# A change to a kernel

A Trainium2 kernel in raw Bass. Each change is traced through the code before it is run; then its result is given, and at the end why.

## The inputs

From the reference program:

~~~python
kernel_name = 'mk_perceiver_d2_seqx_r4_086a09'
~~~

The reference program's inputs, by name, type and shape:

~~~text
x: float32 [4, 256, 256]
ctx_1024: float32 [4, 4096, 256]
_lenS2: int32 [4]
L0_xattn_ln_gamma: float32 [256]
L0_xattn_ln_beta: float32 [256]
L0_xattn_w_q: float32 [256, 1024]
L0_xattn_w_kv: float32 [256, 2048]
L0_xattn_w_out: float32 [1024, 256]
L0_xattn_b_out: float32 [256]
L0_xattn_gate: float32 [1]
L0_attn_w_qkv: float32 [256, 768]
L0_attn_b_qkv: float32 [768]
L0_attn_w_out: float32 [256, 256]
L0_attn_b_out: float32 [256]
L0_ffn_w1s: float32 [256, 1024]
L0_ffn_w2s: float32 [256, 1024]
L0_ffn_w3s: float32 [1024, 256]
L0_ffn_W1: float32 [8, 256, 1024]
L0_ffn_W2: float32 [8, 256, 1024]
L0_ffn_W3: float32 [8, 1024, 256]
L0_ffn_Wg: float32 [256, 8]
L1_xattn_Wq: float32 [256, 256]
L1_xattn_Wk: float32 [256, 256]
L1_xattn_Wv: float32 [256, 256]
L1_xattn_Wo: float32 [256, 256]
L1_attn_W_qkv: float32 [256, 768]
L1_attn_W_proj: float32 [256, 256]
L1_attn_b_proj: float32 [256]
L1_attn_lambda_q1: float32 [8]
L1_attn_lambda_k1: float32 [8]
L1_attn_lambda_q2: float32 [8]
L1_attn_lambda_k2: float32 [8]
L1_attn_subln_w: float32 [16]
L1_ffn_gate_w: float32 [32, 256]
L1_ffn_e_bias: float32 [32]
L1_ffn_up_w: float32 [32, 128, 256]
L1_ffn_down_w: float32 [32, 256, 128]
L1_ffn_shared_up_w: float32 [512, 256]
L1_ffn_shared_down_w: float32 [256, 512]
~~~

## The kernel

This version passes the check below. Parts that the changes do not touch are left out, as marked.

~~~python
from contextlib import ExitStack
import numpy as np
import concourse.bass as bass
from concourse import mybir
F32 = mybir.dt.float32
F32R = mybir.dt.float32r
I32 = mybir.dt.int32
ALU = mybir.AluOpType
ACT = mybir.ActivationFunctionType
AX = mybir.AxisListType
P = 128
B = 4
SQ = 256
SK = 4096
D = 256
KD = D // P
TOK = B * SQ
NT = TOK // P
EPS = 1e-5
class Scope:
# ... lines 21 to 26 left out
    def sem(self, name, ahead=0):
        handle = self.nc.alloc_semaphore(name=f"{self.prefix}_{name}")
        if self.start + ahead:
            self.nc.gpsimd.sem_inc(handle, self.start + ahead)
        return handle
def normalize_and_transpose(nc, name, x, xT, ident, affine=None, twice=False):
    with nc.cleanup_on_exit(), ExitStack() as stack:
# ... lines 34 to 59 left out
        def _(dve):
# ... lines 61 to 65 left out
            for n in range(norms):
# ... lines 67 to 77 left out
                last = n == norms - 1
# ... lines 79 to 85 left out
                if last and affine is not None:
                    dve.wait_ge(affine_in, 32)
                    for t in range(NT):
                        step(dve.tensor_tensor(xn[:, t, :], xn[:, t, :], gb[:, 0, :], ALU.mult))
                        dve.tensor_tensor(xn[:, t, :], xn[:, t, :], gb[:, 1, :], ALU.add).then_inc(xn_ready, 1)
# ... lines 91 to 108 left out
def project_queries(nc, name, w, xT, inner, scale, q_high, q_low):
    blocks = inner // P
    halves = TOK // 512
    with nc.cleanup_on_exit(), ExitStack() as stack:
        s = Scope(nc, stack, name)
        wq = s.sb("wq", [P, KD, inner])
        high = [s.sb(f"high{i}", [P, 512], F32R) for i in range(2)]
        low = [s.sb(f"low{i}", [P, 512], F32R) for i in range(2)]
# ... lines 117 to 128 left out
        def _(sp):
            sp.dma_start(wq[:, :, :], w.rearrange("(k p) n -> p k n", p=P)).then_inc(w_in, 16)
            for n, (m, h) in enumerate(units):
                rows, cols = slice(m * P, (m + 1) * P), slice(h * 512, (h + 1) * 512)
                sp.wait_ge(high_ready, n + 1)
                sp.dma_start(q_high[rows, cols], high[n % 2][:, :].bitcast(F32)).then_inc(high_out[n % 2], 16)
                sp.wait_ge(low_ready, n + 1)
                sp.dma_start(q_low[rows, cols], low[n % 2][:, :].bitcast(F32)).then_inc(low_out[n % 2], 16)
# ... lines 137 to 150 left out
        def _(act):
            for n in range(len(units)):
# ... lines 153 to 159 left out
                act.activation(high[n % 2][:, :], qs[n % 2][:, :], ACT.Copy).then_inc(high_ready, 1)
        @block.vector
        def _(dve):
            for n in range(len(units)):
# ... lines 164 to 166 left out
                dve.tensor_tensor(low[n % 2][:, :], qs[n % 2][:, :], high[n % 2][:, :].bitcast(F32),
                                  ALU.subtract).then_inc(low_ready, 1)
PAIRS = 8
CH = SK // P
# ... lines 171 to 177 stand in the diff
    SLOTS = 4
    HB = CH // 2
    SUMS = CH - 1
    with nc.cleanup_on_exit(), ExitStack() as stack:
        s = Scope(nc, stack, "wa", 1)
        land = [s.sb(f"land{i}", [P, KD, 512]) for i in range(2)]
        stage = [s.sb(f"stage{i}", [P, 2, KD, 512], F32R) for i in range(2)]
        ctx = [s.sb(f"ctx{i}", [P, 2, KD, 512], F32R) for i in range(SLOTS)]
        k_land = s.sb("k_land", [P, KD, P])
        v_land = s.sb("v_land", [P, KD, 2 * P])
        w_k = [s.sb(f"w_k{i}", [P, 2, KD, P], F32R) for i in range(2)]
        w_v = s.sb("w_v", [P, 2, KD, 2 * P], F32R)
        keys = [s.sb(f"keys{h}", [P, SK], F32R) for h in range(2)]
        keys_one = [s.sb(f"keys_one{h}", [P, SK], F32R) for h in range(2)]
# ... lines 192 to 197 stand in the diff
        mrow = s.sb("mrow", [P, 4])
        msplit = s.sb("msplit", [P, 4, 2], F32R)
        o_raw = s.sb("o_raw", [P, SQ])
        rden = s.sb("rden", [P, SQ])
        o_sb = s.sb("o_sb", [P, SQ])
        ps_s = [s.ps(f"ps_s{i}", [P, 512]) for i in range(2)]
        ps_m = s.ps("ps_m", [P, 2, 512])
        ps_k = s.ps("ps_k", [P, 512])
        ps_v = [s.ps(f"ps_v{i}", [P, 2, 2 * P]) for i in range(2)]
        ps_o = s.ps("ps_o", [P, 512])
        land_in = [s.sem(f"land_in{i}") for i in range(2)]
        stored = [s.sem(f"stored{i}") for i in range(2)]
# ... lines 210 to 217 stand in the diff
        s_ready, exp_done, pv_done, summed = (s.sem(n) for n in ("s_ready", "exp_done", "pv_done", "summed"))
        m_done, m_taken, m_link, msplit_ready = (s.sem(n) for n in ("m_done", "m_taken", "m_link", "msplit_ready"))
        mT_done, mrow_ready = s.sem("mT_done"), s.sem("mrow_ready")
        den_done, rden_ready, o_copied, o_ready = (s.sem(n) for n in ("den_done", "rden_ready", "o_copied", "o_ready"))
# ... lines 222 to 224 left out
        def schedule(fori, start, body, end):
            start()
            body(0, 0, settle=False)
            body(0, 1)
            with fori(1, 12) as j:
                body(j, 0)
                body(j, 1)
            with fori(12, 15) as j:
                body(j, 0, produce=False)
                body(j, 1, produce=False)
            body(15, 0, produce=False, more=False)
            body(15, 1, produce=False, prepare=False)
# ... lines 237 to 251 stand in the diff
                    sp.dma_start(qh[slot][half * DH:(half + 1) * DH, :, :].bitcast(F32),
                                 q_high[rows, cols].rearrange("(h d) n -> d h n", h=2)).then_inc(q_in, 16)
                for h in range(2):
                    sp.dma_start(ql[slot][h * DH:(h + 1) * DH, h, :].bitcast(F32),
                                 q_low[bass.ds(i * P + h * DH, DH), cols]).then_inc(q_in, 16)
# ... lines 257 to 267 left out
            def stream(b, k):
                sp.dma_start(ctx[k % SLOTS][:, :, :, :].rearrange("p a k n -> p (a k n)").bitcast(F32),
                             ctx_split[bass.ds((b * CG + k) * P, P), :]).then_inc(ctx_in[k % SLOTS], 16)
            def start():
                sp.wait_ge(fixed, 1 + 4)
# ... lines 273 to 280 stand in the diff
                    if k + 2 < CG:
                        fetch(0, k + 2, k + 2, k % 2)
                    arrived(0, k, k // 2 + 1)
                    if k >= SLOTS:
# ... lines 285 to 291 stand in the diff
                g = a + 1
                turn = wrap and late == 1
                if late == 0 and more:
                    value_weights(j + 1, 0 if wrap else jj + 1)
                if produce:
                    fetch(b + 1, 2 * jj + late, CG + a, late)
                for k in range(CG if prepare else 0):
                    if k < SLOTS and late == 0:
                        sp.wait_ge(vproj_done, 1 + j * HB + 2 * (k + SLOTS) + 2)
                    elif k < SLOTS:
                        sp.wait_ge(kproj_done, 1 + a * CG + k + SLOTS + 1)
                    elif late == 1 and k > SLOTS:
                        sp.wait_ge(vproj_done, 1 + (j + 1) * HB + 2 * (k - SLOTS) + 2)
                    else:
                        sp.wait_ge(kproj_done, 1 + g * CG + k - SLOTS + 1)
                    if turn and k in (0, 1, CG - 1):
                        arrived(b + 1, k, CG // 2 if k != 1 else CG // 2 - 1)
                    stream(b + 1 if turn else b, k)
                    if k == 2:
# ... lines 311 to 317 stand in the diff
                        if settle:
                            leave(a - 1)
                if not prepare:
                    leave(a - 1)
            def body(b, jj, wrap, **how):
                half_body(b, jj, 0, wrap, **how)
                half_body(b, jj, 1, wrap, **how)
            def leave(a):
# ... lines 326 to 332 stand in the diff
            body(0, 3, True)
            with sp.Fori(1, 3) as b:
                with sp.Fori(0, 3) as jj:
                    body(b, jj, False)
                body(b, 3, True)
            with sp.Fori(0, 3) as jj:
                body(3, jj, False, produce=False)
            half_body(3, 3, 0, True, produce=False, more=False)
            half_body(3, 3, 1, True, produce=False, prepare=False)
            leave(G - 1)
# ... lines 343 to 348 stand in the diff
                for h in range(2):
                    out = ps_s[c % 2][:, h * SQ:(h + 1) * SQ]
                    pe.matmul(out, keys[h][:, cols], qh[slot][:, h, :], start=True, stop=False)
                    ins = pe.matmul(out, keys_one[h][:, cols], ql[slot][:, h, :], start=False, stop=True)
                ins.then_inc(s_ready, 1)
            def weigh(a, j, slot, m):
                pe.wait_ge(exp_done, 1 + a * CH + 2 * m + 2)
                pe.wait_ge(v_ready, 1 + j * HB + m + 1)
                if m == 0:
                    pe.wait_ge(o_copied, 1 + a)
                for c in (2 * m, 2 * m + 1):
                    for h in range(2):
                        col = slot * P + h * DH
                        ins = pe.matmul(ps_o[h * DH:(h + 1) * DH, 0:SQ], values[:, c, col:col + DH],
                                        probs[:, c % R, h * SQ:(h + 1) * SQ], start=(c == 0), stop=(c == CH - 1))
# ... lines 364 to 371 stand in the diff
                    for part, of in ((0, 0), (0, 1), (1, 0)):
                        ins = pe.matmul(ps_k[:, :], w_k[slot][:, part, c, :], ctx[k % SLOTS][:, of, c, :],
                                        start=(n == 0), stop=(n == 3 * KD - 1))
                        n += 1
# ... lines 376 to 383 stand in the diff
                    cols = slice((hb % 2 * 2 + i) * P, (hb % 2 * 2 + i + 1) * P)
                    n = 0
                    for c in range(KD):
                        for part, of in ((0, 0), (1, 0), (0, 1)):
                            ins = pe.matmul(ps_v[hb % 2][:, i, :], ctx[k % SLOTS][:, of, c, cols], w_v[:, part, c, :],
                                            start=(n == 0), stop=(n == 3 * KD - 1))
                            n += 1
                ins.then_inc(vproj_done, 1)
            def maximum(g, slot, k, half):
                if k == 0 and half == 0:
                    pe.wait_ge(q_in, 1 + g * 64 + 64)
                    pe.wait_ge(mrow_ready, 1 + g * 2)
                if half == 0:
                    pe.wait_ge(kh_ready, 1 + (g * CG + k) * 2 + 2)
                pe.wait_ge(m_taken, 1 + (g * CG + k) * 2 + half)
                for h in range(2):
                    r = slice(h * DH, (h + 1) * DH)
                    ins = pe.matmul(ps_m[:, h, :], qh[slot][r, h, half * P:(half + 1) * P], keys[h][r, k * 512:(k + 1) * 512],
                                    start=True, stop=True)
                ins.then_inc(m_done, 1)
            def turn_maximum(g):
                pe.wait_ge(msplit_ready, 1 + g + 1)
                for h in range(2):
                    base = DH * (1 - h)
                    for half in range(2):
                        ins = pe.matmul(ps_m[base:base + 2, 0, half * P:(half + 1) * P], msplit[:, 2 * half + h, :].bitcast(F32),
                                        ident[:, :], start=True, stop=True)
# ... lines 411 to 421 stand in the diff
                for k in range(CG):
                    project_keys(0, 0, k)
                    project_values(0, 2 * k)
                    project_values(0, 2 * k + 1)
                    if k:
                        maximum(0, 0, k - 1, 0)
                        maximum(0, 0, k - 1, 1)
                maximum(0, 0, CG - 1, 0)
                maximum(0, 0, CG - 1, 1)
                turn_maximum(0)
            def body(j, late, produce=True, settle=True, prepare=True, more=True):
                a = 2 * j + late
                g, slot, other = a + 1, late, 1 - late
# ... lines 435 to 437 left out
                for k in range(CG):
# ... lines 439 to 446 left out
                    if prepare and k == 1 and settle:
                        pe.wait_ge(rden_ready, 1 + a)
                    if prepare and k:
                        maximum(g, other, k - 1, 0)
                    scores(a, slot, 4 * k + 2)
# ... lines 452 to 472 stand in the diff
                act.wait_ge(land_in[i], 1 + 16 * (n // 2 + 1))
                act.wait_ge(stored[i], 1 + 16 * (n // 2))
                act.activation(stage[i][:, 0, :, :], land[i][:, :, :], ACT.Copy).then_inc(high_ready, 1)
            def take_keys(g, k):
                act.wait_ge(kproj_done, 1 + g * CG + (k + 1))
                cols = slice(k * 512, (k + 1) * 512)
                for h in range(2):
                    r = slice(h * DH, (h + 1) * DH)
                    act.activation(keys[h][r, cols], ps_k[r, :], ACT.Copy).then_inc(kh_ready, 1)
                for h in range(2):
# ... lines 483 to 493 stand in the diff
                act.activation(probs[:, c % R, :], ps_s[c % 2][:, :], ACT.Exp).then_inc(exp_done, 1)
            def take_maximum(g, slot):
                act.wait_ge(mT_done, 1 + g + 1)
                for h in range(2):
                    base = DH * (1 - h)
                    act.activation(ql[slot][base:base + 2, h, :], ps_m[base:base + 2, 0, 0:SQ], ACT.Copy).then_inc(mrow_ready, 1)
            def start():
                for n in range(3):
                    split(n, n % 2)
                for k in range(CG):
                    take_keys(0, k)
# ... lines 505 to 516 stand in the diff
                        take_keys(g, k)
                if prepare:
                    take_maximum(g, 1 - late)
            schedule(act.Fori, start, body, lambda: None)
        @block.vector
        def _(dve):
            def split_low(n, i):
# ... lines 524 to 544 stand in the diff
            def take_low(g, k):
                for h in range(2):
                    hi, lo = slice(h * DH, (h + 1) * DH), slice((1 - h) * DH, (2 - h) * DH)
                    dve.wait_ge(kh_ready, 1 + (g * CG + k) * 2 + (h + 1))
                    dve.tensor_tensor(keys[h][lo, k * 512:(k + 1) * 512], ps_k[hi, :],
                                      keys[h][hi, k * 512:(k + 1) * 512].bitcast(F32),
                                      ALU.subtract).then_inc(kl_ready, 1)
            def take_values(q, hb, old):
                dve.wait_ge(vproj_done, 1 + q * HB + hb + 1)
                if old:
                    dve.wait_ge(pv_done, 1 + (2 * q - 1) * HB + hb + 1)
                dve.tensor_copy(values[:, 2 * hb:2 * hb + 2, :], ps_v[hb % 2][:, :, :]).then_inc(v_ready, 1)
            def finish_maximum(g):
                dve.wait_ge(m_taken, 1 + g * (2 * CG) + 2 * CG)
# ... lines 559 to 563 left out
                dve.scalar_tensor_tensor(msplit[:, :, 1], mrow[:, :], -1.0, msplit[:, :, 0].bitcast(F32),
                                         ALU.mult, ALU.subtract).then_inc(msplit_ready, 1)
            def copy_out(a):
# ... lines 567 to 572 stand in the diff
                dve.wait_ge(rden_ready, 1 + a + 1)
                dve.wait_ge(o_copied, 1 + a + 1)
                dve.wait_ge(o_stored, 1 + 16 * a)
                dve.tensor_tensor(o_sb[:, :], o_raw[:, :], rden[:, :], ALU.mult).then_inc(o_ready, 1)
            def start():
                for i in range(2):
                    dve.memset(ql[i][:, :, :].bitcast(F32), 0.0).then_inc(fixed, 1)
# ... lines 580 to 587 stand in the diff
                    take_low(0, k)
                    take_values(0, 2 * k, False)
                    take_values(0, 2 * k + 1, False)
                    if k:
                        take_maximum(0, k - 1, 0)
# ... lines 593 to 600 stand in the diff
            def body(j, late, produce=True, settle=True, prepare=True, more=True):
                a = 2 * j + late
                g = a + 1
                if settle:
                    divide(a - 1)
                for k in range(CG):
# ... lines 607 to 613 left out
                    if prepare:
                        take_low(g, k)
                    if prepare and late and k >= 1:
# ... lines 617 to 626 stand in the diff
                        take_values(j + 1, HB - 2, True)
                    take_maximum(g, CG - 1, 1)
                    finish_maximum(g)
# ... lines 630 to 634 left out
        def _(pool):
            def add(a, c, first):
                pool.wait_ge(exp_done, 1 + a * CH + c + 1)
                if c == 1:
                    if not first:
                        pool.wait_ge(den_done, 1 + a)
                    pool.tensor_tensor(acc[:, :], probs[:, 0, :], probs[:, 1, :], ALU.add).then_inc(summed, 1)
# ... lines 642 to 651 stand in the diff
    with nc.cleanup_on_exit(), ExitStack() as stack:
        s = Scope(nc, stack, name)
        w_sb = s.sb("w_sb", [P, blocks, D])
# ... lines 655 to 696 left out
        def _(dve):
# ... lines 698 to 702 left out
            for t in range(NT):
# ... lines 704 to 706 left out
                if bias is not None:
                    dve.tensor_tensor(y[t % 2][:, :], pp[t % 2][:, 0:D], bias_sb[:, :], ALU.add).then_inc(step, 1)
# ... lines 709 to 712 left out
                dve.scalar_tensor_tensor(x[:, t, :], y[t % 2][:, :], scale, x[:, t, :],
                                         ALU.mult, ALU.add).then_inc(added, 1)
def narrow_attention(nc, ctxT, w_k, w_v, lens, q_high, q_low, o_out, ident, consts):
    DH = 16
# ... lines 717 to 720 left out
    CR = 4
    VP = 8
    with nc.cleanup_on_exit(), ExitStack() as stack:
# ... lines 724 to 741 left out
        probs = s.sb("probs", [P, RING, 2, 2 * SQ])
# ... lines 743 to 753 left out
        ps_m = [s.ps(f"ps_m{i}", [P, 512]) for i in range(2)]
# ... lines 755 to 757 left out
        kproj_done = s.sem("kproj_done")
        vproj_done = s.sem("vproj_done", CR - 1)
# ... lines 760 to 767 left out
        exp_done = s.sem("exp_done", 2)
        pv_done = s.sem("pv_done", UN)
        m_done = s.sem("m_done")
        m_taken = s.sem("m_taken", 1)
        m_link = s.sem("m_link")
        msplit_ready, mT_done, mrow_ready = s.sem("msplit_ready"), s.sem("mT_done"), s.sem("mrow_ready")
        ov_ready, summed, rden_ready = s.sem("ov_ready"), s.sem("summed"), s.sem("rden_ready")
        o_ready, o_free = s.sem("o_ready"), s.sem("o_free")
        o_stored = nc.alloc_semaphore(name="na_o_stored")
        block = stack.enter_context(nc.Block())
        CONSTS = 10
        def schedule(fori, project, body):
            with fori(0, B) as b:
                project(b)
                body(None, b * PAIRS)
                with fori(0, PAIRS - 1) as i:
                    body(b * PAIRS + i, b * PAIRS + i + 1)
                body(b * PAIRS + (PAIRS - 1), None)
# ... lines 786 to 790 left out
        def _(sp):
# ... lines 792 to 801 left out
            with sp.Fori(0, B) as b:
                for k in range(CG):
                    sp.wait_ge(vproj_done, 1 + b * CG + k)
# ... lines 805 to 807 left out
                with sp.Fori(0, PAIRS) as i:
# ... lines 809 to 811 left out
                    for h in range(2):
                        for part, src in enumerate((q_high, q_high, q_low)):
                            r = h * KR + part * DH
                            sp.dma_start(q_max[r:r + DH, h, :].bitcast(F32),
                                         src[bass.ds(i * (2 * DH) + h * DH, DH), bass.ds(b * SQ, SQ)]).then_inc(qmax_in, 16)
        @block.tensor
        def _(pe):
            def project(b):
                for k in range(CG):
                    pe.wait_ge(ctx_in[k % CR], 1 + b * (16 * CG // CR) + (16 * (k // CR) + 16))
                    for m in range(2):
                        pe.wait_ge(masked, b * (2 * CG) + (2 * k + m + 2))
                        if k == 0:
                            pe.wait_ge(k_ready, 1 + b * (PAIRS * CG))
# ... lines 826 to 849 left out
            def weigh(g, u):
                pe.wait_ge(exp_done, 1 + g * UN + (u + 3))
                if u == 0:
                    pe.wait_ge(values_ready, 1 + g * 4 + 4)
                    pe.wait_ge(o_ready, 1 + g)
                for c in range(2):
                    for h in range(2):
                        r = W * (2 * c + h)
                        ins = pe.matmul(ps_o[r:r + W, 0, :], values[:, 2 * u + c, h, :],
                                        probs[:, u % RING, c, h * SQ:(h + 1) * SQ],
                                        start=(u == 0), stop=(u == UN - 1), tile_position=(0, r))
                ins.then_inc(pv_done, 1)
# ... lines 862 to 873 left out
            def maximum(g, k, j):
                if j == 0:
                    pe.wait_ge(k_ready, 1 + g * CG + (k + 1))
                pe.wait_ge(m_taken, 1 + (g * CG + k) * 4 + j)
                pe.matmul(ps_m[j % 2][:, :], q_max[0:ROWS, j // 2, (j % 2) * P:(j % 2 + 1) * P],
                          keys[0:ROWS, k * 512:(k + 1) * 512], start=True, stop=True).then_inc(m_done, 1)
            def body(ga, gp):
# ... lines 881 to 920 left out
        def _(act):
# ... lines 922 to 942 left out
            def body(ga, gp):
# ... lines 944 to 974 left out
        def _(dve):
# ... lines 976 to 999 left out
            def body(ga, gp):
# ... lines 1001 to 1034 left out
        def _(pool):
# ... lines 1036 to 1043 left out
            def body(ga, gp):
# ... lines 1045 to 1118 left out
def self_attention(nc, name, qkv, o_rows, ident, head_rows, minus_lam=None):
    DV = 16
# ... lines 1121 to 1125 left out
    RS = 4
    TURN, WEIGH = 2, 3
    scale = float(DK) ** -0.5
    with nc.cleanup_on_exit(), ExitStack() as stack:
# ... lines 1130 to 1140 left out
        probs = [s.sb(f"probs{i}", [P, 2, 2 * P]) for i in range(RS)]
# ... lines 1142 to 1156 left out
        rden_ready = s.sem("rden_ready")
# ... lines 1158 to 1196 left out
        def _(pe):
            def prepare(g, j):
# ... lines 1199 to 1222 left out
            def weigh(b, u):
                j, v = divmod(u, UG)
                hp, qh = divmod(v, 2)
                pe.wait_ge(copied[u % 2], 1 + b * UG + (u // 2 + 1))
                if v == 0:
                    pe.wait_ge(o_taken[1 - j], 1 + b + j)
                for h in range(2):
                    for kh in range(2):
                        ins = pe.matmul(out[:, qh, 2 * hp + h, :], probsT[u % 2][:, 2 * h + kh, :],
                                        v_of(j, kh, 2 * hp + h), start=(kh == 0), stop=(kh == 1))
                ins.then_inc(pv_done, 1)
# ... lines 1234 to 1246 left out
        def _(act):
# ... lines 1248 to 1254 left out
            def prepare(g, j, b):
# ... lines 1256 to 1259 left out
            def exponents(b, u):
                j, v = divmod(u, UG)
                act.wait_ge(nm_ready, 1 + b * U + (u + 1 + RS))
                act.wait_ge(turned, 1 + b * U + (u + 1))
                if v == 0:
                    act.wait_ge(o_taken[j], 1 + b)
                for h in range(2):
                    ins = act.activation(probs[u % RS][:, h, :], ps_s[u % RS][:, h, :], ACT.Exp,
                                         bias=nm[u % RS][:, h:h + 1], scale=scale,
                                         accum_out=den[j][:, v % 2, 2 * (v // 2) + h:2 * (v // 2) + h + 1])
                ins.then_inc(exp_ready, 1)
# ... lines 1271 to 1291 left out
        def _(dve):
            def maximum(b, u):
                dve.wait_ge(s_ready, 1 + b * U + (u + 1))
                dve.wait_ge(nm_ready, 1 + b * U + (u + 1))
                dve.tensor_reduce(mx[u % RS][:, :], ps_s[u % RS][:, :, :], AX.X, ALU.max).then_inc(mx_ready, 1)
                dve.wait_ge(mx_ready, 1 + b * U + (u + 1))
                dve.wait_ge(exp_ready, 1 + b * U + (u + 1))
                dve.tensor_scalar(nm[u % RS][:, :], mx[u % RS][:, :], -scale, None, ALU.mult).then_inc(nm_ready, 1)
# ... lines 1300 to 1337 left out
        def _(pool):
            def prepare(g, j, b):
# ... lines 1340 to 1386 left out
def head_rms(nc, rows, weight):
    DV = 16
    DOWN, LIMIT = 2.0 ** -32, 2.0 ** 66
    TOO_BIG = 2.0 ** 128 * DOWN * DOWN
    G = NT * D // DV
# ... lines 1392 to 1437 left out
def route(nc, name, xT, w_gate, weights, rev_index, bias=None):
# ... lines 1439 to 1529 left out
def gated_experts(nc, xT, w1, w2, w3, weights, x):
    E, _, INTER = w1.shape
    IB = INTER // P
    TH = TOK // 512
    HALF = IB // 2
    WIDE = HALF * P
    PIECES = 2 * KD + 2
    RH = 4
    LAG = 2
    with nc.cleanup_on_exit(), ExitStack() as stack:
        s = Scope(nc, stack, "ge", 1)
        land = [[s.sb(f"land{h}_{j}", [P, KD, WIDE]) for j in range(2)] + [s.sb(f"land{h}_2", [P, HALF, D])]
                for h in range(2)]
        high = [[s.sb(f"high{h}_{j}", [P, KD, WIDE], F32R) for j in range(2)]
                + [s.sb(f"high{h}_2", [P, HALF, D], F32R)] for h in range(2)]
        low = [[s.sb(f"low{h}_{j}", [P, KD, WIDE], F32R) for j in range(2)]
# ... lines 1546 to 1556 left out
        w_high = [s.sem(f"w_high{i}") for i in range(2)]
        w_low = [s.sem(f"w_low{i}") for i in range(2)]
# ... lines 1559 to 1574 left out
        def splits(e, n, more):
            if 1 <= n <= PIECES:
                return ((e, 1, n - 1),)
            if more and U // 2 + 2 <= n < U:
                first = (n - U // 2 - 2) * PIECES // (U // 2 - 2)
# ... lines 1580 to 1600 left out
        def _(pe):
            def first(e, n):
# ... lines 1603 to 1650 left out
        def _(dve):
            def split_weights(e, half, i):
                dve.wait_ge(w_in[half], 1 + e * 48 + 48)
                dve.wait_ge(y_done, 1 + RH + e * U - (U // 2 if half == 0 else 0))
                dve.tensor_copy(piece(high, half, i), piece(land, half, i)).then_inc(w_high[half], 1)
# ... lines 1656 to 1661 left out
            def take_low(e, n):
                dve.wait_ge(hh_ready, 1 + e * U + (n + 1))
                dve.tensor_tensor(h_low[n % RH][:, :], hidden[n % RH][:, :], h_high[n % RH][:, :].bitcast(F32),
                                  ALU.subtract).then_inc(hl_ready, 1)
            def add(e, th):
# ... lines 1667 to 1672 left out
                for i in range(4):
                    t = 4 * th + i
                    dve.scalar_tensor_tensor(x[:, t, :], ps_y[:, t, :], weight[:, t:t + 1], x[:, t, :],
                                             ALU.mult, ALU.add).then_inc(added, 1)
# ... lines 1677 to 1687 left out
            dve.tensor_tensor(x_low[:, :, :], xT[:, :, :], x_high[:, :, :].bitcast(F32), ALU.subtract).then_inc(x_split, 1)
            dve.wait_ge(w_in[0], 1 + 48)
            for i in range(PIECES):
                dve.tensor_copy(piece(high, 0, i), piece(land, 0, i)).then_inc(w_high[0], 1)
            each_expert(dve.Fori, expert)
        @block.gpsimd
        def _(pool):
            def split_weights(e, half, i):
                pool.wait_ge(w_high[half], 1 + e * PIECES + (i + 1))
                pool.tensor_tensor(piece(low, half, i), piece(land, half, i), piece(high, half, i).bitcast(F32),
                                   ALU.subtract).then_inc(w_low[half], 1)
# ... lines 1699 to 1705 left out
def squared_experts(nc, xT, up, down, weights, x):
    E = up.shape[0]
    TH = TOK // 512
    with nc.cleanup_on_exit(), ExitStack() as stack:
# ... lines 1710 to 1765 left out
        def _(dve):
            def add(e, n):
# ... lines 1768 to 1773 left out
                for i in range(4):
                    t = 4 * (n % 2) + i
                    dve.scalar_tensor_tensor(x[:, t, :], ps_y[n % 2][:, i, :], weight[:, t:t + 1], x[:, t, :],
                                             ALU.mult, ALU.add).then_inc(added, 1)
# ... lines 1778 to 1786 left out
def perceiver(nc, a):
    with nc.cleanup_on_exit(), ExitStack() as stack:
        s = Scope(nc, stack, "g")
        x = s.sb("x", [P, NT, D])
        ident = s.sb("ident", [P, P])
        ones = s.sb("ones", [P, P])
        loaded, stored = s.sem("loaded"), s.sem("stored")
        def scratch(name, rows, cols):
            return nc.dram_tensor(name, [rows, cols], F32).ap()
        q_high0, q_low0, oT0 = scratch("q_high0", 1024, TOK), scratch("q_low0", 1024, TOK), scratch("oT0", B * 1024, SQ)
# ... lines 1797 to 1802 stand in the diff
            @block.sync
            def _(sp):
                sp.dma_start(x[:, :, :], x_rows).then_inc(loaded, 16)
                sp.dma_start(ident[:, :], a["ident"]).then_inc(loaded, 16)
                sp.dma_start(ones[:, :], a["ones"]).then_inc(loaded, 16)
                sp.wait_ge(loaded, 48)
        def queries(name, w, inner, scale, high, low, affine=None):
# ... lines 1810 to 1813 left out
        def attend_self(name, w_qkv, b_qkv, qkv, head_rows, w_out, b_out, lambdas=None, subln_w=None):
# ... lines 1815 to 1818 left out
            with ExitStack() as inner_stack:
# ... lines 1820 to 1826 left out
                self_attention(nc, name + "_core", qkv, o, ident, head_rows, lam)
                if subln_w is not None:
                    head_rms(nc, o, subln_w)
# ... lines 1830 to 1836 stand in the diff
        with ExitStack() as inner_stack:
            inner = Scope(nc, inner_stack, "f0")
            xT = inner.sb("xT", [P, KD, TOK])
            weights = inner.sb("weights", [P, a["w1_all"].shape[0], NT])
# ... lines 1841 to 1848 left out
        with ExitStack() as inner_stack:
            inner = Scope(nc, inner_stack, "f1")
            xT = inner.sb("xT", [P, KD, TOK])
            weights = inner.sb("weights", [P, a["up_all"].shape[0], NT])
# ... lines 1853 to 1913 left out
~~~

## The check

Each version is built for the chip and then run in the instruction-level simulator with its race detector on. The run must end, and the outputs must be finite and agree with the reference within bounds. A version can fail by a data race, a semaphore race, a deadlock, NaN or inf, wrong values, a read of memory that it has not written, or a refusal by the build. The simulator fills memory that was never written with NaN and refuses most reads of bytes that still belong to an earlier tile.

## Change 1, to the kernel above

~~~diff
--- before.py
+++ after.py
@@ -171,7 +171,7 @@
 CG = SK // 512
 UN = CH // 2
 RING = 4
-def wide_attention(nc, ctxT, w_kv, q_high, q_low, ctx_split, o_out, ident, ones):
+def wide_attention(nc, ctxT, w_kv, q_high, q_low, ctx_split, w_split, o_out, ident, ones):
     DH = 64
     G = B * PAIRS
     R = 8
@@ -192,6 +192,9 @@
         values = s.sb("values", [P, CH, 2 * P])
         probs = s.sb("probs", [P, R, 2 * SQ])
         acc = s.sb("acc", [P, 2 * SQ])
+        acc_odd = land[0][:, 0, :]
+        w_stage = [probs[:, 2 * i:2 * i + 2, :].rearrange("p a (k j n) -> p a k j n", k=KD, j=2).bitcast(F32R) for i in range(2)]
+        w_land = [probs[:, 4 + i, :].rearrange("p (k j n) -> p k j n", k=KD, j=2) for i in range(2)]
         qh = [s.sb(f"qh{i}", [P, 2, SQ], F32R) for i in range(2)]
         ql = [s.sb(f"ql{i}", [P, 2, SQ], F32R) for i in range(2)]
         mx = s.sb("mx", [P, 2, 2, CG])
@@ -210,8 +213,11 @@
         high_ready, low_ready = s.sem("high_ready"), s.sem("low_ready")
         ctx_in = [s.sem(f"ctx_in{i}") for i in range(SLOTS)]
         wk_in, wv_in = s.sem("wk_in"), s.sem("wv_in")
-        wk_high, wk_ready = s.sem("wk_high"), s.sem("wk_ready")
-        wv_high, wv_ready = s.sem("wv_high"), s.sem("wv_ready")
+        first_in, first_high, first_ready = s.sem("first_in"), s.sem("first_high"), s.sem("first_ready")
+        w_land_in = [nc.alloc_semaphore(name=f"wa_w_land_in{i}") for i in range(2)]
+        w_high, w_low = s.sem("w_high"), s.sem("w_low")
+        w_stored = [nc.alloc_semaphore(name=f"wa_w_stored{i}") for i in range(2)]
+        odd_summed = s.sem("odd_summed")
         q_in = s.sem("q_in")
         kproj_done, kh_ready, kl_ready, one_ready = (s.sem(n) for n in ("kproj_done", "kh_ready", "kl_ready", "one_ready"))
         vproj_done, v_ready = s.sem("vproj_done"), s.sem("v_ready")
@@ -237,15 +243,21 @@
             end()
         @block.sync
         def _(sp):
-            def weights(g, i):
-                sp.wait_ge(wk_ready, 1 + g)
-                sp.dma_start(k_land[:, :, :], w_kv[:, bass.ds(i * P, P)].rearrange("(k p) n -> p k n", p=P)
+            def split_of(i):
+                return w_split[bass.ds(i * P, P), :].rearrange("p (a k j n) -> p (a k) j n", a=2, k=KD, j=2)
+            def weights(g, i, slot):
+                if not isinstance(g, int) or g >= 2:
+                    sp.wait_ge(kproj_done, 1 + (g - 1) * CG)
+                sp.dma_start(w_k[slot][:, :, :, :].rearrange("p a k n -> p (a k) n").bitcast(F32), split_of(i)[:, :, 0, :]
                              ).then_inc(wk_in, 16)
             def value_weights(q, i):
-                sp.wait_ge(wv_ready, 1 + q)
-                sp.dma_start(v_land[:, :, :],
-                             w_kv[:, bass.ds(i * (2 * P) + PAIRS * P, 2 * P)].rearrange("(k p) n -> p k n", p=P)
-                             ).then_inc(wv_in, 16)
+                sp.wait_ge(vproj_done, 1 + q * HB)
+                for h in range(2):
+                    sp.dma_start(w_v[:, :, :, h * P:(h + 1) * P].rearrange("p a k n -> p (a k) n").bitcast(F32),
+                                 split_of(2 * i + h)[:, :, 1, :]).then_inc(wv_in, 16)
+            def weights_stored(n):
+                for i in range(min(n, 2)):
+                    sp.wait_ge(w_stored[i], 16 * ((n + 1 - i) // 2))
             def queries(b, i, slot):
                 rows, cols = bass.ds(i * P, P), bass.ds(b * SQ, SQ)
                 for half in range(2):
@@ -273,8 +285,9 @@
                 for n in range(2):
                     sp.dma_start(land[n][:, :, :], ctxT[0:1, :, n * 512:(n + 1) * 512].rearrange("o (k p) n -> p (o k) n", p=P)
                                  ).then_inc(land_in[n], 16)
-                weights(0, 0)
-                value_weights(0, 0)
+                sp.dma_start(k_land[:, :, :], w_kv[:, 0:P].rearrange("(k p) n -> p k n", p=P)).then_inc(first_in, 16)
+                sp.dma_start(v_land[:, :, :], w_kv[:, PAIRS * P:(PAIRS + 2) * P].rearrange("(k p) n -> p k n", p=P)
+                             ).then_inc(first_in, 16)
                 queries(0, 0, 0)
                 for k in range(CG):
                     store(k, k % 2)
@@ -285,7 +298,8 @@
                         sp.wait_ge(vproj_done, 1 + 2 * (k - SLOTS) + 2)
                     stream(0, k)
                     if k == 3:
-                        weights(1, 1)
+                        weights_stored(1)
+                        weights(1, 1, 1)
             def half_body(b, jj, late, wrap, produce=True, settle=True, prepare=True, more=True):
                 j = 4 * b + jj
                 a = 2 * j + late
@@ -311,7 +325,7 @@
                         sp.wait_ge(s_ready, 1 + a * CH)
                         queries(b + 1 if turn else b, 0 if turn else 2 * jj + late + 1, 1 - late)
                     if k == 3 and (more or late == 1):
-                        weights(g + 1, late if wrap else 2 * jj + late + 2)
+                        weights(g + 1, late if wrap else 2 * jj + late + 2, late)
                     if k == 5:
                         if produce:
                             store(CG + a, late)
@@ -326,7 +340,9 @@
                 sp.wait_ge(o_ready, 1 + a + 1)
                 sp.dma_start(o_out[bass.ds(a * P, P), :], o_sb[:, :]).then_inc(o_stored, 16)
             start()
+            weights_stored(3)
             half_body(0, 0, 0, False, settle=False)
+            weights_stored(PAIRS)
             half_body(0, 0, 1, False)
             with sp.Fori(1, 3) as jj:
                 body(0, jj, False)
@@ -343,6 +359,8 @@
             sp.wait_ge(o_stored, 1 + 16 * G)
         @block.tensor
         def _(pe):
+            def hinted(first, last):
+                return nc.Fori(first, last, engines=bass.OrderedEngineSet([pe.engine]), hint_back_edge=True)
             def scores(a, slot, c):
                 pe.wait_ge(exp_done, a * CH + c)
                 cols = slice(c * P, (c + 1) * P)
@@ -364,8 +382,10 @@
                 ins.then_inc(pv_done, 1)
             def project_keys(g, slot, k):
                 pe.wait_ge(ctx_in[k % SLOTS], 1 + 16 * (g * (CG // SLOTS) + k // SLOTS + 1))
-                if k == 0:
-                    pe.wait_ge(wk_ready, 1 + g + 1)
+                if k == 0 and isinstance(g, int) and g == 0:
+                    pe.wait_ge(first_ready, 1 + 1)
+                elif k == 0:
+                    pe.wait_ge(wk_in, 1 + 16 * g)
                 pe.wait_ge(kl_ready, 1 + (g * CG + k) * 2)
                 n = 0
                 for c in range(KD):
@@ -376,8 +396,10 @@
                 ins.then_inc(kproj_done, 1)
             def project_values(q, hb):
                 k = hb // 2
-                if hb == 0:
-                    pe.wait_ge(wv_ready, 1 + q + 1)
+                if hb == 0 and isinstance(q, int) and q == 0:
+                    pe.wait_ge(first_ready, 1 + 2)
+                elif hb == 0:
+                    pe.wait_ge(wv_in, 1 + 32 * q)
                 pe.wait_ge(ctx_in[k % SLOTS], 1 + 16 * (2 * q * (CG // SLOTS) + k // SLOTS + 1))
                 pe.wait_ge(v_ready, q * HB + hb)
                 for i in range(2):
@@ -411,11 +433,21 @@
                 ins.then_inc(mT_done, 1)
             def denominator(a):
                 pe.wait_ge(summed, 1 + (a + 1) * SUMS)
-                pe.wait_ge(m_taken, 1 + (a + 2) * (2 * CG) if not isinstance(a, int) else 1 + min(a + 2, G) * (2 * CG))
+                pe.wait_ge(m_taken, 1 + (a + 2) * (2 * CG))
                 pe.wait_ge(rden_ready, 1 + a)
                 for h in range(2):
                     ins = pe.matmul(ps_m[h * DH:(h + 1) * DH, 1, 0:SQ], ones[:, 0:DH], acc[:, h * SQ:(h + 1) * SQ],
                                     start=True, stop=True)
+                ins.then_inc(den_done, 1)
+            def last_denominator():
+                pe.wait_ge(summed, 1 + (G - 1) * SUMS + HB - 1)
+                pe.wait_ge(odd_summed, 1 + HB - 1)
+                pe.wait_ge(m_taken, 1 + G * (2 * CG))
+                pe.wait_ge(rden_ready, 1 + G - 1)
+                for h in range(2):
+                    out = ps_m[h * DH:(h + 1) * DH, 1, 0:SQ]
+                    pe.matmul(out, ones[:, 0:DH], acc[:, h * SQ:(h + 1) * SQ], start=True, stop=False)
+                    ins = pe.matmul(out, ones[:, 0:DH], acc_odd[:, h * SQ:(h + 1) * SQ], start=False, stop=True)
                 ins.then_inc(den_done, 1)
             def start():
                 pe.wait_ge(fixed, 1 + 4)
@@ -452,21 +484,30 @@
                     scores(a, slot, 4 * k + 3)
                     if prepare:
                         project_keys(g, other, k)
-                    weigh(a, j, slot, 2 * k)
+                    if k < CG - 1 or not prepare:
+                        weigh(a, j, slot, 2 * k)
                     if prepare and k:
                         maximum(g, other, k - 1, 1)
                     if prepare and late and k >= 2:
                         project_values(j + 1, 2 * (k - 1) + 1)
-                if prepare:
+                if prepare and late:
                     maximum(g, other, CG - 1, 0)
+                    project_values(j + 1, HB - 2)
+                    maximum(g, other, CG - 1, 1)
+                    weigh(a, j, slot, HB - 2)
+                    project_values(j + 1, HB - 1)
+                    turn_maximum(g)
+                elif prepare:
                     if more:
-                        project_values(j + 1, HB - 2 if late else 0)
+                        project_values(j + 1, 0)
+                    maximum(g, other, CG - 1, 0)
+                    weigh(a, j, slot, HB - 2)
                     maximum(g, other, CG - 1, 1)
                     if more:
-                        project_values(j + 1, HB - 1 if late else 1)
+                        project_values(j + 1, 1)
                     turn_maximum(g)
                 weigh(a, j, slot, HB - 1)
-            schedule(pe.Fori, start, body, lambda: denominator(G - 1))
+            schedule(hinted, start, body, last_denominator)
         @block.scalar
         def _(act):
             def split(n, i):
@@ -483,11 +524,16 @@
                     r = slice(h * DH, (h + 1) * DH)
                     act.wait_ge(kh_ready, 1 + (g * CG + k) * 2 + (h + 1))
                     act.activation(keys_one[h][r, cols], keys[h][r, cols].bitcast(F32), ACT.Copy).then_inc(one_ready, 1)
-            def exponents(a, c, first):
+            def exponents(a, c, first, last):
                 act.wait_ge(s_ready, 1 + a * CH + c + 1)
                 if c >= R:
                     act.wait_ge(pv_done, 1 + a * HB + (c - R) // 2 + 1)
-                    act.wait_ge(summed, 1 + a * SUMS + max(c - R - 1, 0) + 1)
+                    if last and c % 2:
+                        act.wait_ge(odd_summed, 1 + max((c - R - 1) // 2, 1))
+                    elif last:
+                        act.wait_ge(summed, 1 + a * SUMS + max((c - R) // 2, 1))
+                    else:
+                        act.wait_ge(summed, 1 + a * SUMS + max(c - R - 1, 0) + 1)
                 elif not first:
                     act.wait_ge(pv_done, 1 + (a - 1) * HB + (c + CH - R) // 2 + 1)
                     act.wait_ge(summed, 1 + (a - 1) * SUMS + c + CH - R)
@@ -505,12 +551,14 @@
                     if k + 3 < CG:
                         split(k + 3, (k + 3) % 2)
                 take_maximum(0, 0)
+                for i in range(2):
+                    act.wait_ge(w_stored[i], 16 * (PAIRS // 2))
             def body(j, late, produce=True, settle=True, prepare=True, more=True):
                 a = 2 * j + late
                 g = a + 1
                 for k in range(CG):
                     for c in range(4 * k, 4 * k + 4):
-                        exponents(a, c, not settle)
+                        exponents(a, c, not settle, not prepare)
                         if produce and c == 5:
                             split(CG + a, late)
                     if prepare:
@@ -524,21 +572,16 @@
                 dve.wait_ge(high_ready, 1 + n + 1)
                 dve.tensor_tensor(stage[i][:, 1, :, :], land[i][:, :, :], stage[i][:, 0, :, :].bitcast(F32),
                                   ALU.subtract).then_inc(low_ready, 1)
-            def split_weights(g, slot):
-                dve.wait_ge(wk_in, 1 + 16 * g + 16)
-                if not isinstance(g, int) or g >= 2:
-                    dve.wait_ge(kproj_done, 1 + (g - 1) * CG)
-                dve.tensor_copy(w_k[slot][:, 0, :, :], k_land[:, :, :]).then_inc(wk_high, 1)
-                dve.wait_ge(wk_high, 1 + g + 1)
-                dve.tensor_tensor(w_k[slot][:, 1, :, :], k_land[:, :, :], w_k[slot][:, 0, :, :].bitcast(F32),
-                                  ALU.subtract).then_inc(wk_ready, 1)
-            def split_value_weights(q):
-                dve.wait_ge(wv_in, 1 + 16 * q + 16)
-                dve.wait_ge(vproj_done, 1 + q * HB)
-                dve.tensor_copy(w_v[:, 0, :, :], v_land[:, :, :]).then_inc(wv_high, 1)
-                dve.wait_ge(wv_high, 1 + q + 1)
+            def split_first_weights():
+                dve.wait_ge(first_in, 1 + 32)
+                dve.tensor_copy(w_k[0][:, 0, :, :], k_land[:, :, :]).then_inc(first_high, 1)
+                dve.wait_ge(first_high, 1 + 1)
+                dve.tensor_tensor(w_k[0][:, 1, :, :], k_land[:, :, :], w_k[0][:, 0, :, :].bitcast(F32),
+                                  ALU.subtract).then_inc(first_ready, 1)
+                dve.tensor_copy(w_v[:, 0, :, :], v_land[:, :, :]).then_inc(first_high, 1)
+                dve.wait_ge(first_high, 1 + 2)
                 dve.tensor_tensor(w_v[:, 1, :, :], v_land[:, :, :], w_v[:, 0, :, :].bitcast(F32),
-                                  ALU.subtract).then_inc(wv_ready, 1)
+                                  ALU.subtract).then_inc(first_ready, 1)
             def take_maximum(g, k, half):
                 dve.wait_ge(m_done, 1 + (g * CG + k) * 2 + half + 1)
                 dve.tensor_reduce(mx[:, half, :, k], ps_m[:, :, :], AX.X, ALU.max).then_inc(m_taken, 1)
@@ -567,6 +610,15 @@
                 dve.wait_ge(pv_done, 1 + a * HB + HB)
                 dve.wait_ge(o_ready, 1 + a)
                 dve.tensor_copy(o_raw[:, :], ps_o[:, 0:SQ]).then_inc(o_copied, 1)
+            def add_odd(c):
+                dve.wait_ge(exp_done, 1 + (G - 1) * CH + c + 1)
+                if c == 1:
+                    return
+                if c == 3:
+                    dve.tensor_tensor(acc_odd, probs[:, 1, :], probs[:, 3, :], ALU.add).then_inc(odd_summed, 1)
+                    return
+                dve.wait_ge(odd_summed, 1 + (c - 3) // 2)
+                dve.tensor_tensor(acc_odd, acc_odd, probs[:, c % R, :], ALU.add).then_inc(odd_summed, 1)
             def divide(a):
                 dve.wait_ge(den_done, 1 + a + 1)
                 dve.reciprocal(rden[:, :], ps_m[:, 1, 0:SQ]).then_inc(rden_ready, 1)
@@ -580,8 +632,7 @@
                 for h in range(2):
                     dve.memset(keys_one[h][(1 - h) * DH:(2 - h) * DH, :].bitcast(F32), 1.0).then_inc(fixed, 1)
                 split_low(0, 0)
-                split_weights(0, 0)
-                split_value_weights(0)
+                split_first_weights()
                 split_low(1, 1)
                 split_low(2, 0)
                 for k in range(CG):
@@ -593,8 +644,6 @@
                         take_maximum(0, k - 1, 1)
                     if k + 3 < CG:
                         split_low(k + 3, (k + 3) % 2)
-                    if k == 5:
-                        split_weights(1, 1)
                 take_maximum(0, CG - 1, 0)
                 take_maximum(0, CG - 1, 1)
                 finish_maximum(0)
@@ -617,10 +666,9 @@
                         take_values(j + 1, 2 * (k - 1) + 1, True)
                     if produce and k == 1:
                         split_low(CG + a, late)
-                    if prepare and k == 3 and (more or late == 1):
-                        split_weights(g + 1, late)
-                        if late == 0:
-                            split_value_weights(j + 1)
+                    if not prepare:
+                        for c in range(4 * k + 1, 4 * k + 4, 2):
+                            add_odd(c)
                 if prepare:
                     take_maximum(g, CG - 1, 0)
                     if late:
@@ -642,10 +690,51 @@
                     return
                 pool.wait_ge(summed, 1 + a * SUMS + c - 1)
                 pool.tensor_tensor(acc[:, :], acc[:, :], probs[:, c % R, :], ALU.add).then_inc(summed, 1)
+            def add_even(c):
+                a = G - 1
+                pool.wait_ge(exp_done, 1 + a * CH + c + 1)
+                if c == 0:
+                    pool.wait_ge(den_done, 1 + a)
+                    return
+                if c == 2:
+                    pool.tensor_tensor(acc[:, :], probs[:, 0, :], probs[:, 2, :], ALU.add).then_inc(summed, 1)
+                    return
+                pool.wait_ge(summed, 1 + a * SUMS + c // 2 - 1)
+                pool.tensor_tensor(acc[:, :], acc[:, :], probs[:, c % R, :], ALU.add).then_inc(summed, 1)
+            def load_weights(n):
+                pair = (n + 1) % PAIRS
+                for j in range(2):
+                    pool.dma_start(w_land[n % 2][:, :, j, :],
+                                   w_kv[:, (pair + j * PAIRS) * P:(pair + j * PAIRS + 1) * P].rearrange("(k p) n -> p k n", p=P)
+                                   ).then_inc(w_land_in[n % 2], 16)
+            def split_weights(n):
+                pair = (n + 1) % PAIRS
+                land, high, low = w_land[n % 2], w_stage[n % 2][:, 0, :, :, :], w_stage[n % 2][:, 1, :, :, :]
+                pool.wait_ge(w_land_in[n % 2], 32 * (n // 2 + 1))
+                if n >= 2:
+                    pool.wait_ge(w_stored[n % 2], 16 * (n // 2))
+                pool.tensor_copy(high, land[:, :, :, :]).then_inc(w_high, 1)
+                pool.wait_ge(w_high, 1 + n + 1)
+                pool.tensor_tensor(low, land[:, :, :, :], high.bitcast(F32), ALU.subtract).then_inc(w_low, 1)
+                pool.wait_ge(w_low, 1 + n + 1)
+                pool.dma_start(w_split[pair * P:(pair + 1) * P, :],
+                               w_stage[n % 2][:, :, :, :, :].rearrange("p a k j n -> p (a k j n)").bitcast(F32)
+                               ).then_inc(w_stored[n % 2], 16)
+                if n + 2 < PAIRS:
+                    load_weights(n + 2)
+            def start():
+                load_weights(0)
+                load_weights(1)
+                for n in range(PAIRS):
+                    split_weights(n)
             def body(j, late, produce=True, settle=True, prepare=True, more=True):
+                if not prepare:
+                    for c in range(0, CH, 2):
+                        add_even(c)
+                    return
                 for c in range(1, CH):
                     add(2 * j + late, c, not settle)
-            schedule(pool.Fori, lambda: None, body, lambda: None)
+            schedule(pool.Fori, start, body, lambda: None)
 def project_out(nc, name, oT, inner, w, x, bias=None, gate=None):
     blocks = inner // P
     in_dram = len(oT.shape) == 2
@@ -1797,6 +1886,7 @@
         q_high1, q_low1, oT1 = scratch("q_high1", D, TOK), scratch("q_low1", D, TOK), scratch("oT1", B * D, SQ)
         qkv0, qkv1 = scratch("qkv0", TOK, 3 * D), scratch("qkv1", TOK, 3 * D)
         ctx_split = scratch("ctx_split", B * CG * P, 2 * KD * 512)
+        w_split = scratch("w_split", PAIRS * P, 4 * KD * P)
         x_rows = a["x"].rearrange("b (t p) d -> p (b t) d", p=P)
         out_rows = a["out"].rearrange("b (t p) d -> p (b t) d", p=P)
         with nc.Block() as block:
@@ -1830,7 +1920,7 @@
                 transpose_rows(nc, name + "_turn", o, oT, ident)
                 project_out(nc, name + "_out", oT, D, w_out, x, b_out)
         queries("x0", a["L0_xattn_w_q"], 1024, 0.125, q_high0, q_low0, (a["L0_xattn_ln_gamma"], a["L0_xattn_ln_beta"]))
-        wide_attention(nc, a["ctxT"], a["L0_xattn_w_kv"], q_high0, q_low0, ctx_split, oT0, ident, ones)
+        wide_attention(nc, a["ctxT"], a["L0_xattn_w_kv"], q_high0, q_low0, ctx_split, w_split, oT0, ident, ones)
         project_out(nc, "x0_out", oT0, 1024, a["L0_xattn_w_out"], x, a["L0_xattn_b_out"], a["L0_xattn_gate"])
         attend_self("s0", a["L0_attn_w_qkv"], a["L0_attn_b_qkv"], qkv0, a["head_rows0"],
                     a["L0_attn_w_out"], a["L0_attn_b_out"])
~~~

### Trace

1. The hunks in order.
   - Signature: adds `w_split`.
   - Aliases: `acc_odd` on `land[0]`, `w_stage` on `probs` slots 0-3, `w_land` on slots 4-5.
   - Semaphores: `first_*`, `w_land_in`, `w_high`, `w_low`, `w_stored`, `odd_summed` arrive; `wk_high/ready` and `wv_high/ready` go.
   - SP: `weights` and `value_weights` now load `w_k` and `w_v` straight from `w_split`.
   - SP start and body: first weights land in `k_land`/`v_land`; `weights_stored` gates are added.
   - PE: a hinted loop, new weight waits, `last_denominator`, reordered tail.
   - ACT: waits for the last group and a `w_stored` gate.
   - DVE: weight splits are removed except the first; `add_odd` is new.
   - Pool: `add_even`, `load_weights`, `split_weights`, `start`.
   - Caller: the DRAM scratch `w_split`.

2. Are the shapes right? A slot of `probs` holds 512 floats, and k·j·n = 2·2·128 = 512. `w_split` has 4·KD·P = 1024 columns, and a·k·j·n = 1024. In `w_v[:, :, :, h*P:(h+1)*P]` the steps are 512 for a and 256 for k, so `(a k)` merges. Pair 7+1 mod 8 = 0 is stored last, and the value columns are `(pair + 8) * P`, which matches the old `PAIRS * P` offset. No SBUF tensor is added.

3. Does Pool's preparation order itself? `w_land_in` starts at 0. Load n=0 makes two increments of 16, and the wait is 32. Load n=2 is issued after `w_low` reaches 1+n+1 = 2, so both reads of `w_land[0]` are finished. For n=2 the wait is 64. Staging slot 0 is rewritten only after `w_stored[0]` >= 16. For n=6 the wait is 48, after stores 0, 2 and 4. Each stage has one store in flight, so these counts are unambiguous.

4. Can SP read `w_split` early? `weights_stored(1)` waits 16 on store 0, which is pair 1, and `weights(1, 1, 1)` reads pair 1. `weights_stored(3)` waits 32 and 16, covering pairs 1, 2, 3; `value_weights(1, 1)` reads 2 and 3, and `weights(2, 2, 0)` reads 2. `weights_stored(8)` waits 64 and 64, all four stores each. ACT waits 64 on both before its first write of `probs`, so the aliases are closed.

5. The last group's sums, a=31. Pool makes 15 increments (c=2,4,...,30); `last_denominator` waits `1 + 31*31 + 15`. DVE makes 15 (c=3,...,31) and the wait is `1 + 15`. Slot reuse: c=9 overwrites c=1, read by the first odd sum, wait 2; c=13 overwrites c=5, the second, wait 3; c=31 overwrites c=23, the 11th, wait 12. Even c=8 waits for the first sum, c=12 for the second, c=30 for the 11th. All exact. `acc` is rewritten only after `den_done` >= 1+31. `land[0]` has its last chunk at n=30 in j=11, long consumed by DVE itself.

6. Is the PSUM accumulation legal? Each half of `last_denominator` starts with `start=True` on its own 64 partitions, so the two groups occupy different quadrants. The Trainium skill's PSUM page gives the clearing by bank and written quadrant, so the second start does not clear the first half's bits. `rden_ready` >= 32 orders the previous read.

7. Does the reordered tail hang? In the late half, PE issues maximum(7,0), values 14, maximum(7,1), weigh 14, values 15. DVE takes maximum(7,0) and then `take_values(j + 1, HB - 2, True)`, which waits `pv_done` for weigh 14. PE reaches weigh 14 because maximum(7,1) needs only `m_taken` of (7,0). Values 15 needs `v_ready` of values 13. Exponents 28-31 need weighs up to index 11. No cycle appears in the printed lines.

8. Value weights: `value_weights(q)` waits `vproj_done` >= 1+16q, so every projection of q-1 is done and its loads have landed. The PE wait `1 + 32 * q` can be met only by the two loads of q. The count and the destination reuse both hold.

9. Key weights: is `wk_in` equally ordered? Loads for groups 1, 2, 3, ... share one semaphore. PE waits `1 + 16 * g`. The destination guard is `kproj_done >= 1 + (g - 1) * CG`. For g=2 this is 9, reached when group 0 is projected. PE has then not necessarily passed its wait `wk_in >= 17` for group 1. Load 2 can therefore be issued while load 1 is unfinished.

10. Does another SP wait close this? Between load 1 (start, k=3) and load 2 (first half body, k=3), SP waits on `vproj_done` up to 17, on `kproj_done` for group 0, on `low_ready`, on `w_stored`, on stores and on `s_ready` >= 1. None follows from the first group-1 projection. A middle trip, a=5: load 7 waits `kproj_done` >= 49, groups 0-5; the k=3 stream waits the same 49; `s_ready` >= 1+5·32 shows scores of group 4. Load 6 is consumed only by `project_keys(6, ...)`, which would raise it to 50. Nothing shows that load 6 has landed. The final trip, load 31 at a=29, is alike.

11. The removed code closed exactly this: `sp.wait_ge(wk_ready, 1 + g)` meant load g-1 had arrived and been split. The Trainium skill's DMA page says completion is not FIFO per issuing engine, and that two transfers in flight on one semaphore can fill each other's count. The wait for 17 can thus be met by part of load 1 plus part of load 2, letting PE read `w_k[1]` partly unwritten. That load 1 is usually long finished changes the timing, not the ordering.

12. Remaining places. `first_ready` is raised twice by DVE in order, and PE waits 2 and 3. `denominator` without `min` asks at most for group 31, since the last is replaced. Pool writing F32R and DMA through a bitcast break no stated rule. `nc.Fori` with `hint_back_edge` and several body lines are left out of what can be decided here.

13. Weighing: data slots, sums and staging close by count. The unclosed place is `wk_in`, first exposed with loads 1 and 2. The forecast is a semaphore race on the PE wait in `project_keys`; the chance of a pass rests on the detector treating SP's well-separated loads as ordered.

Verdict before the run: it fails with a semaphore race (chance of passing: 36 in 100).

### Result

The version passed the check. It also gave the right result on a Trainium2 chip.

## Why change 1 passed

A near version deadlocked:

~~~text
DeadlockException: Deadlock detected!
simulate(): machine quiescent with 6 timeline(s) still parked — deadlock:
  The program has branches, so an instruction said to be still to come may never run.
  Core 0: PE is stuck at I-6900 (EventSemaphore, just before kernel.py:449): wa_summed (Sem134) is 977 and must be >= 978. Everything found on this core that adds to it has run; PL I-12125 (TensorTensor, kernel.py:703) is the last in program order.
  Core 0: DVE is stuck at I-10823 (Reciprocal, kernel.py:624): wa_den_done (Sem141) is 32 and must be >= 33. PE I-6905 (Matmult, kernel.py:450) would add 1, but comes 5 instructions after I-6900, where PE is stuck.
[cut]
~~~

From that version to this one:

~~~diff
--- before.py
+++ after.py
@@ -441,5 +441,5 @@
                 ins.then_inc(den_done, 1)
             def last_denominator():
-                pe.wait_ge(summed, 1 + (G - 1) * SUMS + HB)
+                pe.wait_ge(summed, 1 + (G - 1) * SUMS + HB - 1)
                 pe.wait_ge(odd_summed, 1 + HB - 1)
                 pe.wait_ge(m_taken, 1 + G * (2 * CG))
~~~

The near version's message pins the closing count. It waited `1 + (G - 1) * SUMS + HB` = 1 + 31·31 + 16 = 978, but `add_even` increments `summed` only for c = 2, 4, ..., 30. That is 15 times, giving 977. PE parked there, so `den_done` stayed at 32 and DVE's reciprocal parked too. This version waits `HB - 1`, with `odd_summed` waiting 1 + 15 for the DVE half. The deciding rule there comes from code and message: sixteen terms need fifteen additions.

The doubted place, `wk_in`, is kept right by the context streams. Load a+1 is issued in body a-1 after stream k=3, and streams k=4 to 7 follow it on SP's queue. Before load a+2, SP waits at k=3 of body a for the key or value projection of the preceding stream 7, and PE made that projection only after the full `ctx_in` count. Both DMAs span 128 rows, hence 16 engines. The DMA page says a semaphore increment lands only after every earlier write from that SDMA engine, so load a+1 and its increments had landed. That this is what the checker credits is likely, since no message shows it. The chip result was right.

The trace in hindsight. Step 10 went wrong with "Nothing shows that load 6 has landed". It examined whether the consumer of load 6 had run, and never which later DMAs had completed. Load 7 follows SP's wait for `kproj_done` >= 49, so group 5's chunk 7 had been projected. That needed the full count of the stream issued after load 6, on the same 16 engines. The first pair closes likewise: `vproj_done` >= 17 needs stream(0, 7), issued after `weights(1, 1, 1)`.

Step 9's "Load 2 can therefore be issued while load 1 is unfinished" is false for the same reason. Step 11 cited the non-FIFO warning without its companion rule on strongly ordered increments. The warning bites when a later DMA uses fewer engines, or when two loads are truly in flight on one semaphore and a wait takes less than their total. Step 11 was right that `wk_ready` ordered the old loads, but wrong that its removal left none. Step 13 inherits the error. Step 5's counts hold, and they contain the near version's fault: 15 additions by Pool.

To carry over. When DMA loads share a semaphore and a direct wait between them is removed, check whether an intervening DMA that follows on the same queue, on all the same SDMA engines, was fully awaited before the next load. When a reduction is split in two, recount the additions of each half against its closing wait.
